# A change to a kernel

A Trainium2 kernel in raw Bass. Each change is traced through the code before it is run; then its result is given, and at the end why.

## The inputs

The reference program's inputs, by name, type and shape:

~~~text
L0_attn_x: float32 [16, 1024, 256]
L0_attn_q_w: float32 [256, 256]
L0_attn_q_b: float32 [256]
L0_attn_k_w: float32 [256, 256]
L0_attn_k_b: float32 [256]
L0_attn_v_w: float32 [256, 256]
L0_attn_v_b: float32 [256]
L0_attn_o_w: float32 [256, 256]
L0_attn_o_b: float32 [256]
L0_ffn_w_gate: float32 [704, 256]
L0_ffn_w_up: float32 [704, 256]
L0_ffn_w_down: float32 [256, 704]
L0_c: float32 [16, 256]
L0_wmod: float32 [256, 1536]
~~~

## The kernel

This version passes the check below. Parts that the changes do not touch are left out, as marked.

~~~python
import math
from contextlib import ExitStack
import concourse.bass as bass
from concourse import mybir
ALU = mybir.AluOpType
ACT = mybir.ActivationFunctionType
AX = mybir.AxisListType
F32 = mybir.dt.float32
BF16 = mybir.dt.bfloat16
I32 = mybir.dt.int32
U32 = mybir.dt.uint32
P = 128
BANK = 512
B, S, D = 16, 1024, 256
H, HD = 16, 16
G = 4
NG = H // G
T = S // P
C = D // P
FF = 704
FH = FF // 2
GU = 2 * FF // P
FC = -(-FF // P)
BLOCK = 16
EPS = 1e-5
SPLIT = 6 * HD
KS = SPLIT + 6
KT = KS + 3
Q_PARTS = (0, 0, 0, 1, 1, 2)
K_PARTS = (0, 1, 2, 0, 1, 0)
VW = HD + 1
MASKED = -3.0e38
MAGIC = 1.5 * 2.0 ** 22
BELOW = 1.0 - 2.0 ** -24
RSQRT_GUESS = float(0x5F3759DF)
UNITS = (("q", 0), ("k", 0), ("q", 1), ("k", 1))
PART_SLOT = (0, 1, 2, 0)
P_SLOTS = 3
NPAIR = T // 2
JOBS = NPAIR + T
STEPS = [(kt, c) for kt in range(T) for c in range(2) if c == 1 or kt < T // 2]
NS = len(STEPS)
DIAGONAL = [s for s, (kt, c) in enumerate(STEPS) if c == kt // (T // 2)]
def span(s):
    kt, c = STEPS[s]
    q0 = max(kt * P, c * BANK)
    return q0, (c + 1) * BANK - q0
class Plan:
    SPAN = 215.0
    RINGS = {"A": ("PE", "ACT"), "D": ("PE", "DVE"), "Q": ("DVE", "POOL")}
    def __init__(self):
        self.jobs, self.order = {}, {e: [] for e in ("PE", "ACT", "DVE", "POOL", "SP")}
    def add(self, engine, event, cost, due, *after, lag=0.06, ring=None, takes=None, lock=None):
        self.jobs[engine, event] = (cost, due, [a for a in after if a], lag, ring, takes, lock)
    def settle(self):
        done, free = {}, {e: 0.0 for e in self.order}
        filled = {r: [] for r in self.RINGS}
        emptied = {r: 0 for r in self.RINGS}
        gone = {r: [] for r in self.RINGS}
        held = None
        left = dict(self.jobs)
        while left:
            best = None
            for key, (cost, due, after, lag, ring, takes, lock) in left.items():
                if any(a in left for a in after):
                    continue
                t = max([free[key[0]]] + [done[a] for a in after if a in done])
                if ring:
                    n = len(filled[ring])
                    if n - emptied[ring] >= 2:
                        continue
                    if n >= 2:
                        t = max(t, gone[ring][n - 2])
                    if ring == "A" and held is not None and (lock is None or lock[0] != held):
                        continue
                if takes and filled[takes][emptied[takes]:emptied[takes] + 1] != [key[1]]:
                    continue
                rank = (max(t, free[key[0]] + 0.05), due)
                if best is None or rank < best[0]:
                    best = (rank, key, t)
            assert best, sorted(left)[:20]
            _, key, t = best
            cost, due, after, lag, ring, takes, lock = left.pop(key)
            engine, event = key
            free[engine] = t + cost
            done[key] = t + cost + lag
            self.order[engine].append(event)
            if ring:
                filled[ring].append(event)
                if lock:
                    held = None if lock[1] else lock[0]
            if takes:
                emptied[takes] += 1
                gone[takes].append(done[key])
        self.length = max(free.values())
        self.rings = filled
        return self
def plan(here, prev, nxt):
    p = Plan()
    L = p.SPAN
    def pe(event, cost, due, *after, ring, on, takes_cost, then=(), lock=None):
        p.add("PE", event, cost, due, *after, lag=0.22, ring=ring, lock=lock)
        p.add(on, event, takes_cost, due, ("PE", event), *then, takes=ring)
    def follow(name, *event):
        return (name, event) if (name, event) in p.jobs else None
    if prev:
# ... lines 107 to 150 left out
        last, n = None, 0
# ... lines 152 to 178 left out
                pe(("TR", c, hf), 0.45, 0.08 * L + c, ("DVE", ("N3", 0)), ("DVE", ("N3", 1)), ("PE", ("O", NPAIR - 1)) if prev else None,
                   ring="A", on="ACT", takes_cost=0.8)
        last = None
        for u in range(4):
            for hf in range(2):
                due = (0.12 + 0.12 * u) * L
                pe(("U", u, hf), 1.73, due, ("ACT", ("TR", 0, hf)), ("ACT", ("TR", 1, hf)), last, ring="A", on="ACT", takes_cost=0.7,
                   then=(("POOL", ("SPL", u - 2)),) if u >= 2 else ())
                last = ("PE", ("U", u, hf))
            p.add("POOL", ("SPL", u), 6.4, due, ("ACT", ("U", u, 0)), ("ACT", ("U", u, 1)), ("POOL", ("SPL", u - 1)) if u else None,
                  *((("SP", ("MOVE", 0, g)) for g in (0, 1)) if u == 3 else ()))
        for u, g in ((0, 0), (1, 0), (0, 1), (1, 1), (2, 2), (3, 2), (2, 3), (3, 3)):
            p.add("SP", ("MOVE", u, g), 3.9, (g + 1) * L / NG, ("POOL", ("SPL", u)),
                  ("PE", ("T", g, NS - 1, G - 1)) if here else None,
                  ("SP", ("TOP", g + 1)) if here and g + 1 < NG else None, lag=6.0)
        for v in range(2):
            pe(("V", v), 3.45, L, ("ACT", ("TR", 0, 1)), ("ACT", ("TR", 1, 1)), ("ACT", ("T", NG - 1, NS - 1, G - 1)) if here else None,
               ("PE", ("V", 0)) if v else None, ring="D", on="DVE", takes_cost=1.25,
               then=(("PE", ("PV", NG - 1, NS - 1)),) if here else ())
    last, n = None, 0
    for g in range(1 if here else NG, (NG if nxt else NG - 1) + 1):
        for i in range(G):
            for qt in range(T):
                w = (qt + 1) * P
                due = L * n / (NG * G * T) - 8.0 if here else 10.0
                pe(("S", g, i, qt), 0.42e-3 * w + 0.02, due, last, *((("SP", ("MOVE", u, 0)) for u in (0, 1)) if g == NG else ()),
                   ring="D", on="DVE", takes_cost=0.2 + 1.042e-3 * w,
                   then=(("DVE", ("SM", g - 1)),) if (i, qt) == (0, 0) and ("DVE", ("SM", g - 1)) in p.jobs else ())
                last = ("PE", ("S", g, i, qt))
                n += 1
        p.add("DVE", ("SM", g), 1.4, due, ("DVE", ("S", g, G - 1, T - 1)), follow("DVE", "MT", g - 1))
        pe(("MT", g), 0.07, due, ("DVE", ("SM", g)), ring="D", on="DVE", takes_cost=0.25)
        p.add("SP", ("TOP", g), 0.7, due - 30.0, ("DVE", ("MT", g)), lag=4.0)
    return p.settle()
SETUP = ([("CT",)] + [("MM", n) for n in range(3)] + [("MC",)]
         + [("WT", n) for n in range(-(-GU // 2))] + [("WD", m, k) for m in range(C) for k in range(2)])
SETUP_A = [e for e in SETUP if e[0] in ("CT", "MC", "WT", "WD")]
SETUP_D = [e for e in SETUP if e[0] == "MM"]
PLANS = {"start": plan(False, False, True), "first": plan(True, False, True), "each": plan(True, True, True),
         "last": plan(True, True, False), "tail": plan(False, True, False)}
ROUNDS = B - 2
class Ring:
    def __init__(self, name):
        jobs = {s: list(PLANS[s].rings[name]) for s in PLANS}
        jobs["start"] = (SETUP_A if name == "A" else SETUP_D) + jobs["start"]
        self.places = {s: {e: n for n, e in enumerate(jobs[s])} for s in jobs}
        self.bases, n = {}, 0
        for s in jobs:
            self.bases[s] = n
            n += len(jobs[s]) * (ROUNDS if s == "each" else 1)
        assert len(jobs["each"]) % 2 == 0
        self.per = len(jobs["each"])
        self.at("start", 0)
    def at(self, section, i):
        self.place, self.base, self.i = self.places[section], self.bases[section], i if section == "each" else 0
        return self
    def number(self, event):
        return self.base + self.place[event]
    def index(self, event):
        return self.i * self.per + self.number(event)
    def slot(self, event):
        return self.number(event) % 2
STEP_COST = {"O": 2, "LR": 11, "XA": 2, "XR": 3, "XQ": 3, "HR": 3, "HQ": 3, "N1": 2, "N2": 11, "SM": 3, "ON": 1}
class Tally:
    def __init__(self):
        self.n, self.base, self.i, self.each = 0, 0, 0, 0
    def at(self, section, i):
        self.base += self.n + (self.each * (ROUNDS - 1) if section == "last" else 0)
        self.n, self.i = 0, i if section == "each" else 0
        self.each = sum(STEP_COST.get(e[0], 0) for e in PLANS["each"].order["DVE"])
        return self
    def up(self):
        self.n += 1
    def now(self):
        return self.i * self.each + (self.base + self.n)
def hold(eng, passed, sem, value):
    eng.wait_ge(sem, value)
    if not isinstance(value, int):
        eng.sem_inc(passed, 1)
LAST_TURN = {s: [[e for e in PLANS[s].order["ACT"] if e[0] == "TR" and e[2] == hf][-1] for hf in range(2)]
             for s in PLANS if ("TR", 0, 0) in PLANS[s].order["ACT"]}
def adaln_block(nc, x, wq, bq, wk, bk, wv, bv, wo, bo, w_gu, w_down, cond, w_mod, out):
    start_slope = 2.0 ** (-8.0 / H)
    slopes = [start_slope * start_slope ** i for i in range(H)]
    rows_dram = nc.dram_tensor("rows_dram", (B, 4 * D), F32).ap()
    with ExitStack() as ctx:
        def sb(name, shape, dt=F32):
            return ctx.enter_context(nc.sbuf_tensor(name, shape, dt))
        def sem(name):
            return ctx.enter_context(nc.semaphore(name))
        d_ring = ctx.enter_context(nc.psum_tensor("d_ring", [P, 2, 2 * BANK], F32))
        a_ring = ctx.enter_context(nc.psum_tensor("a_ring", [P, 2, BANK], F32))
        o_acc = ctx.enter_context(nc.psum_tensor("o_acc", [P, 2 * BANK], F32))
        qa = [sb(f"qa{g}", [P, G, S], BF16) for g in range(NG)]
        ka = [sb(f"ka{g}", [P, G, S], BF16) for g in range(NG)]
# ... lines 274 to 279 left out
        qk = [xa_flat[:, n * S:(n + 1) * S] for n in range(2)]
        xr = sb("xr", [P, T, D])
        featT = sb("featT", [P, C, S])
        oT = sb("oT", [P, S])
        otok = sb("otok", [P, T, D])
        ga_row = sb("ga_row", [P, D])
        ffn_rows = sb("ffn_rows", [P, 3, D])
        cb_row, sb_row, gb_row = (ffn_rows[:, n, :] for n in range(3))
        obg = sb("obg", [P, D])
        xb = [sb(f"xb{n}", [P, 2 * D]) for n in range(2)]
        xqT = [sb(f"xqT{n}", [P, C, 2 * P]) for n in range(2)]
        hid = [sb(f"hid{n}", [P, FC * P]) for n in range(2)]
        tm = [sb(f"tm{n}", [P, FF]) for n in range(2)]
        hqT = [sb(f"hqT{n}", [P, FC, P]) for n in range(2)]
        delta = [sb(f"delta{n}", [P, D]) for n in range(2)]
        wqT, wkT, wvT, woT, wog = (sb(n, [P, C, D]) for n in ("wqT", "wkT", "wvT", "woT", "wog"))
        wguT = sb("wguT", [P, C, 2 * FF])
        wdT = sb("wdT", [P, FC, D])
        bqc, bkc = sb("bqc", [P, C]), sb("bkc", [P, C])
        bv_row, bo_row = sb("bv_row", [P, D]), sb("bo_row", [P, D])
        modc = sb("modc", [P, 2 * C, B])
        mask = sb("mask", [P, S], BF16)
        maskT = sb("maskT", [P, P], BF16)
        ident, identb = sb("ident", [P, P]), sb("identb", [P, P], BF16)
        stats = sb("stats", [P, T, 6])
        mv, rs = ([sb(f"{n}{k}", shape) for k in range(2)] for n, shape in (("mv", [P, T, 2]), ("rs", [P, T])))
        ve, tn = sb("ve", [P, T]), sb("tn", [P, T])
        top = sb("top", [P, G * T])
        top_rest = sb("top_rest", [P, G * T])
        top_parts = sb("top_parts", [P, 3, G * T], BF16)
        topT = [sb(f"topT{n}", [3 * G * T, P], BF16) for n in range(2)]
        rden = [sb(f"rden{n}", [P, T, G]) for n in range(2)]
        amax, inv = ({k: sb(n + k, [P, w // BLOCK]) for k, w in (("X", 2 * D), ("H", FF))} for n in ("amax", "inv"))
        scales = {k: [sb(f"scale{k}{n}", [P, w // BLOCK]) for n in range(2)] for k, w in (("X", 2 * D), ("H", FF))}
        tiniest = sb("tiniest", [P, FF // BLOCK])
        w_mod_sb = qa[0][:, 0:3, :].rearrange("p a n -> p (a n)").bitcast(F32)
        w_mod_sb2 = qa[1][:, 0:3, :].rearrange("p a n -> p (a n)").bitcast(F32)
        wraw = xr[:, :, :].rearrange("p t f -> p (t f)")
        wraw2 = otok[:, :, :].rearrange("p t f -> p (t f)")
        c_sb = arena[0:B, 0:D]
        csT = arena[:, D:D + C * B].rearrange("p (c n) -> p c n", c=C)
        mod = arena[0:B, 2 * D:8 * D].rearrange("p (a f) -> p a f", a=6)
        gate_abs = arena[0:B, 8 * D:9 * D]
# ... lines 323 to 329 left out
        d_full, d_free = sem("d_full"), sem("d_free")
# ... lines 331 to 345 left out
        sp_passed, act_passed, pool_passed, dve_passed = (sem(n) for n in ("sp_passed", "act_passed", "pool_passed", "dve_passed"))
# ... lines 347 to 351 left out
        mod_ready, static_rows, wq_ready = (sem(n) for n in ("mod_ready", "static_rows", "wq_ready"))
        def d_slot(ring, event):
            return d_ring[:, ring.slot(event), :]
        def a_slot(ring, event):
            return a_ring[:, ring.slot(event), :]
        def quantised(section, p, event):
            jobs = [e for e in PLANS[section].order["DVE"] if e[0] in ("XQ", "HQ")]
            return p * JOBS + (jobs.index(event) + 1)
        def sections(eng, run):
            run("start", None, 0)
            run("first", 0, 0)
            with eng.Fori(0, ROUNDS) as i:
                run("each", i + 1, i)
            run("last", B - 1, 0)
            run("tail", B, 0)
        block = ctx.enter_context(nc.Block())
        @block.sync
        def _(sp):
# ... lines 370 to 382 left out
            for dst, src in ((bv_row, bv), (bo_row, bo)):
                sp.dma_start(dst[:, :], src.broadcast_to((P, D))).then_inc(w_in[2], 16)
            sp.wait_ge(tiny_set, 1)
            sp.dma_start(slope_col[SPLIT:KS, :], slope_row[0:1, 0:6, :]).then_inc(slope_in, 16)
            sp.dma_start(is_a[SPLIT:KS, :], slope_row[0:1, 6, 0:6]).then_inc(slope_in, 16)
            sp.dma_start(is_b[SPLIT:KS, :], slope_row[0:1, 7, 0:6]).then_inc(slope_in, 16)
            sp.wait_ge(mod_ready, 1)
            for n, src in enumerate((2, 4, 3, 5)):
# ... lines 391 to 398 left out
            def batch_tiles(a, b, r):
                return a[bass.ds(b, 1)].rearrange("o (t p) f -> p (o t) f", p=P)[:, 2 * r:2 * r + 2, :]
            def run(section, b, i):
# ... lines 402 to 405 left out
                for e in PLANS[section].order["SP"]:
                    kind = e[0]
                    if kind == "GROW":
                        if section != "first":
                            hold(sp, sp_passed, wog_ready, b)
                        sp.dma_start(ga_row[:, :], rows_dram[bass.ds(b, 1), 0:D].broadcast_to((P, D))).then_inc(ga_in, 16)
                    elif kind == "FROW":
                        if section != "first":
# ... lines 414 to 416 left out
                    elif kind == "XIN":
# ... lines 418 to 420 left out
                        else:
                            sp.wait_ge(a_full, Ring("A").at("start", 0).index(("WD", C - 1, 1)) + 1)
                        sp.dma_start(xr[:, 2 * r:2 * r + 2, :], batch_tiles(x, b, r)).then_inc(xr_in[r], 16)
                    elif kind == "OUT":
# ... lines 425 to 443 left out
                    elif kind == "TOP":
                        g = e[1]
                        hold(sp, sp_passed, d_free, Dr.index(("MT", g)) + 1)
                        sp.dma_start(qa[g % NG][KS:KT, :, :], topT[g % 2][:, :]).then_inc(top_in[g % NG], 16)
            sections(sp, run)
            for r in range(NPAIR):
# ... lines 450 to 452 left out
        def _(pe):
            A, Dr = Ring("A"), Ring("D")
            def open_a(e, *read):
                done = max([A.number(e) - 1] + [A.number(r) + 1 for r in read])
                if done > 0:
                    pe.wait_ge(a_free, A.i * A.per + done)
                return a_slot(A, e)
            def open_d(e):
                if Dr.number(e) >= 2:
                    pe.wait_ge(d_free, Dr.index(e) - 1)
                return d_slot(Dr, e)
            def setup():
                for e in SETUP:
# ... lines 466 to 473 left out
                    elif kind == "MM":
# ... lines 475 to 477 left out
                        for c, w in enumerate((w_mod_sb, w_mod_sb2)):
                            mm = pe.matmul(ps[0:B, 0:BANK], csT[:, c, :], w[:, e[1] * BANK:(e[1] + 1) * BANK],
                                           start=(c == 0), stop=(c == C - 1))
                        mm.then_inc(d_full, 1)
                    elif kind == "MC":
                        ps = open_a(e)
# ... lines 484 to 508 left out
            def run(section, b, i):
# ... lines 510 to 513 left out
                for e in PLANS[section].order["PE"]:
# ... lines 515 to 522 left out
                        mm = pe.matmul(ps[:, 0:w], ka[g][0:KT, h, kt * P:(kt + 1) * P], qa[g][0:KT, h, q0:q0 + w],
                                       start=True, stop=s not in DIAGONAL, skip_group_check=True)
                        if s in DIAGONAL:
                            mm = pe.matmul(ps[:, 0:P], identb[:, :], maskT[:, :], start=False, stop=True,
                                           skip_group_check=True)
                        mm.then_inc(a_full, 1)
                    elif kind == "PV":
                        _, g, s = e
                        kt, c = STEPS[s]
                        q0, w = span(s)
                        if s == 0:
                            if g == 0:
                                pe.wait_ge(va_ready, b + 1)
                            pe.wait_ge(o_free, (b * NG + g) * 2 + 2)
                        pe.wait_ge(a_free, A.index(("T", g, s, G - 1)) + 1)
                        for h in range(G):
                            mm = pe.matmul(o_acc[32 * h:32 * h + VW, q0:q0 + w], va[:, kt, g * G + h, :],
                                           probs[:, s % P_SLOTS, h, 0:w], start=(kt == 0),
                                           stop=(kt == (c + 1) * (T // 2) - 1), skip_group_check=True)
                        mm.then_inc(pv_done, 1)
                    elif kind == "S":
                        _, g, h, qt = e
                        w = (qt + 1) * P
                        ps = open_d(e)
                        if h == 0 and qt == 0:
                            gg = g % NG
                            for u in (2 * (gg // 2), 2 * (gg // 2) + 1):
                                pe.wait_ge(part_in[u, gg], (n if g == NG else b) * 96 + 96)
                        for a in range(0, w, BANK):
                            z = min(w, a + BANK)
                            mm = pe.matmul(ps[:, a:z], qa[g % NG][0:KS, h, qt * P:(qt + 1) * P],
                                           ka[g % NG][0:KS, h, a:z], start=True, stop=True)
                        mm.then_inc(d_full, 1)
                    elif kind == "MT":
                        ps = open_d(e)
                        pe.wait_ge(top_ready, (b * NG + e[1] if section != "start" else 0) + 1)
                        pe.transpose(ps[0:3 * G * T, 0:P // 2].bitcast(BF16),
                                     top_parts[:, :, :].rearrange("p a n -> p (a n)"), identb[:, :]).then_inc(d_full, 1)
                    elif kind == "ON":
                        ps = open_d(e)
                        pe.wait_ge(o_free, ((p if e[1] == NG - 1 else b) * NG + e[1]) * 2 + 4)
                        for t in range(T):
                            mm = pe.transpose(ps[:, t * P:(t + 1) * P], oT[:, t * P:(t + 1) * P], ident[:, :])
                        mm.then_inc(d_full, 1)
                    elif kind == "TR":
                        _, c, hf = e
                        ps = open_a(e)
                        pe.wait_ge(xn_ready, n * 2 + (hf + 1))
                        for t in range(4):
                            mm = pe.transpose(ps[:, t * P:(t + 1) * P], xa[:, 4 * hf + t, c * P:(c + 1) * P], ident[:, :])
                        mm.then_inc(a_full, 1)
                    elif kind == "U":
                        _, u, hf = e
# ... lines 576 to 582 left out
                    elif kind == "V":
                        ps = open_d(e)
                        pe.wait_ge(a_free, A.index(LAST_TURN[section][e[1]]) + 1)
                        for t in range(4):
                            for c in range(C):
                                mm = pe.matmul(ps[:, t * D:(t + 1) * D], featT[:, c, (4 * e[1] + t) * P:(4 * e[1] + t + 1) * P],
                                               wvT[:, c, :], start=(c == 0), stop=(c == C - 1))
                        mm.then_inc(d_full, 1)
                    elif kind == "OT":
                        _, c, hf = e
                        ps = open_a(e)
                        pe.wait_ge(d_free, Dr.index(("ON", NG - 1)) + 1)
                        for t in range(4):
                            mm = pe.transpose(ps[:, t * P:(t + 1) * P], otok[:, 4 * hf + t, c * P:(c + 1) * P], ident[:, :])
                        mm.then_inc(a_full, 1)
                    elif kind == "O":
# ... lines 599 to 603 left out
                        for j in range(2):
                            t = 2 * e[1] + j
                            for c in range(C):
                                mm = pe.matmul(ps[:, j * D:(j + 1) * D], featT[:, c, t * P:(t + 1) * P], wog[:, c, :],
                                               start=(c == 0), stop=(c == C - 1))
                        mm.then_inc(d_full, 1)
                    elif kind == "XT":
                        r = e[1]
# ... lines 612 to 619 left out
                    elif kind in ("GA", "UP"):
# ... lines 621 to 628 left out
                        else:
                            ps = open_d(e)
                            for k in range(2):
                                for c in range(C):
                                    mm = pe.matmul(ps[:, k * BANK:k * BANK + FH], src[:, c, :],
                                                   wguT[:, c, FF + k * FH:FF + (k + 1) * FH],
                                                   start=(c == 0), stop=(c == C - 1))
                            mm.then_inc(d_full, 1)
                    elif kind == "HT":
                        _, t, k = e
# ... lines 639 to 644 left out
                    elif kind == "DN":
# ... lines 646 to 648 left out
                        for c in range(FC):
                            mm = pe.matmul(ps[:, 0:D], hqT[t % 2][:, c, :], wdT[:, c, :], start=(c == 0), stop=(c == FC - 1))
                        mm.then_inc(d_full, 1)
            pe.wait_ge(w_in[2], 16 * 8)
            setup()
            sections(pe, run)
        @block.scalar
        def _(act):
            A, Dr = Ring("A"), Ring("D")
            def setup():
                for e in SETUP_A:
# ... lines 660 to 665 left out
                    elif kind == "MC":
                        for g in range(NG):
                            act.wait_ge(pos_ready, 1)
                            act.wait_ge(ones_set, g + 1)
                            nc.scalar.copy(ka[g][SPLIT:KS, :, :],
                                           pos_a[SPLIT:KS, :].unsqueeze(1).broadcast_to((6, G, S))).then_inc(key_rows, 1)
                        act.wait_ge(a_full, full)
                        nc.scalar.copy(modc[:, :, :], ps[:, 0:2 * C * B].rearrange("p (c n) -> p c n", n=B)).then_inc(a_free, 1)
# ... lines 674 to 689 left out
            def run(section, b, i):
# ... lines 691 to 693 left out
                for e in PLANS[section].order["ACT"]:
                    kind = e[0]
                    if kind == "CO":
                        act.wait_ge(pv_done, (b * NG + (e[1] + 1)) * NS)
                        for c in range(2):
                            nc.scalar.copy(oT[:, c * BANK:(c + 1) * BANK], o_acc[:, c * BANK:(c + 1) * BANK]).then_inc(o_free, 1)
                        continue
                    ps = a_slot(A, e)
# ... lines 702 to 711 left out
                    elif kind == "TR":
# ... lines 713 to 715 left out
                        nc.scalar.activation(featT[:, c, hf * BANK:(hf + 1) * BANK], ps[:, :], ACT.Identity,
                                             bias=modc[:, C + c, at_n], scale=modc[:, c, at_n]).then_inc(a_free, 1)
                    elif kind == "U":
                        _, u, hf = e
# ... lines 720 to 724 left out
                        nc.scalar.activation(qk[u % 2][:, hf * BANK:(hf + 1) * BANK], ps[:, :], ACT.Identity,
                                             bias=bias[:, m:m + 1], scale=factor).then_inc(a_free, 1)
                    elif kind == "OT":
                        _, c, hf = e
                        act.wait_ge(a_full, full)
                        nc.scalar.copy(featT[:, c, hf * BANK:(hf + 1) * BANK], ps[:, :]).then_inc(a_free, 1)
                    elif kind == "XT":
                        act.wait_ge(a_full, full)
# ... lines 733 to 742 left out
                                       ps[:, 0:nch * P].rearrange("p (c n) -> p c n", n=P)).then_inc(a_free, 1)
            act.wait_ge(w_in[0], 48)
            nc.scalar.activation(c_sb[:, :], c_sb[:, :], ACT.Silu).then_inc(cs_ready, 1)
            act.wait_ge(w_in[2], 16 * 8)
            nc.scalar.mul(bqc[:, :], bqc[:, :], 1.0 / math.sqrt(HD)).then_inc(cs_ready, 1)
            act.wait_ge(cs_ready, 2)
            setup()
            act.wait_ge(o_clear, 1)
            act.sem_inc(o_free, 2)
            sections(act, run)
        @block.gpsimd
        def _(pool):
            A, Dr = Ring("A"), Ring("D")
            nc.gpsimd.memset(ident[:, :], 0.0).then_inc(mask_set, 1)
            nc.gpsimd.memset(identb[:, :], 0.0).then_inc(mask_set, 1)
            nc.gpsimd.memset(mask[:, :], 0.0).then_inc(mask_set, 1)
            nc.gpsimd.memset(maskT[:, :], 0.0).then_inc(mask_set, 1)
            pool.wait_ge(mask_set, 4)
            for m in (ident, identb):
                nc.gpsimd.affine_select(out=m[:, :], in_=m[:, :], compare_op=ALU.not_equal, fill=1.0, base=0,
                                        pattern=[[-1, P]], channel_multiplier=1).then_inc(ident_set, 1)
            nc.gpsimd.affine_select(out=mask[:, S - P:S], in_=mask[:, S - P:S], compare_op=ALU.is_ge, fill=MASKED, base=0,
                                    pattern=[[-1, P]], channel_multiplier=1).then_inc(ident_set, 1)
            nc.gpsimd.affine_select(out=maskT[:, :], in_=maskT[:, :], compare_op=ALU.is_ge, fill=MASKED, base=0,
                                    pattern=[[1, P]], channel_multiplier=-1).then_inc(ident_set, 1)
            nc.gpsimd.memset(wdT[:, FC - 1, :], 0.0).then_inc(pool_set, 1)
            for n, (dst, base, pattern) in enumerate(((pos_a, -S // 2, [[P, T], [0, P]]), (pos_b, 0, [[0, T], [1, P]]))):
                pool.wait_ge(pool_set, n + 1)
                nc.gpsimd.iota(dst[SPLIT:KS, :].rearrange("p (t n) -> p t n", t=T), pattern=pattern, base=base,
                               channel_multiplier=0, allow_small_or_imprecise_dtypes=True).then_inc(pool_set, 1)
            pool.wait_ge(pool_set, 3)
            nc.gpsimd.memset(ones[SPLIT:KS, :], 1.0).then_inc(pool_set, 1)
            pool.wait_ge(pool_set, 4)
            for g in range(NG):
                nc.gpsimd.memset(ka[g][SPLIT:KT, :, :], 1.0).then_inc(ones_set, 1)
                pool.wait_ge(ones_set, g + 1)
            for m in range(2):
                nc.gpsimd.memset(hid[m][:, FF:FC * P], 0.0).then_inc(pad_clear, 1)
            def split(u, n):
                dst = parts[PART_SLOT[u]]
                if u == 3:
                    for g in (0, 1):
                        pool.wait_ge(part_in[0, g], n * 96 + 96)
# ... lines 786 to 789 left out
                for hf in range(2):
                    hold(pool, pool_passed, a_free, A.index(("U", u, hf)) + 1)
                nc.gpsimd.tensor_scalar(dst[:, 0, :], qk[u % 2], 1.0, 1.0, ALU.mult, ALU.mult).then_inc(high_done, 1)
                pool.wait_ge(high_done, n * 4 + (u + 1))
                nc.gpsimd.tensor_tensor(qk[u % 2], qk[u % 2], dst[:, 0, :], ALU.subtract).then_inc(rest_done, 1)
                hold(pool, pool_passed, rest_done, n * 4 + (u + 1))
                nc.gpsimd.tensor_scalar(dst[:, 1, :], qk[u % 2], 1.0, 1.0, ALU.mult, ALU.mult).then_inc(mid_done, 1)
                pool.wait_ge(mid_done, n * 4 + (u + 1))
                nc.gpsimd.tensor_tensor(dst[:, 2, :], qk[u % 2], dst[:, 1, :], ALU.subtract).then_inc(split_done, 1)
            def run(section, b, i):
                A.at(section, i)
# ... lines 801 to 803 left out
                for e in PLANS[section].order["POOL"]:
# ... lines 805 to 807 left out
                    elif kind == "OB":
                        pool.wait_ge(ga_in, b * 16 + 16)
                        if section != "first":
                            pool.wait_ge(folded, b * NPAIR)
                        nc.gpsimd.tensor_tensor(obg[:, :], bo_row[:, :], ga_row[:, :], ALU.mult).then_inc(obg_ready, 1)
                    elif kind == "WG":
                        if section != "first":
                            pool.wait_ge(d_full, Dr.index(("O", NPAIR - 1)) + 1)
                        nc.gpsimd.tensor_tensor(wog[:, :, :], woT[:, :, :],
                                                ga_row[:, :].unsqueeze(1).broadcast_to((P, C, D)), ALU.mult).then_inc(wog_ready, 1)
                    elif kind == "FOLD":
                        t = 2 * e[1]
                        pool.wait_ge(obg_ready, b + 1)
                        pool.wait_ge(xr_in[e[1]], b * 16 + 16)
                        nc.gpsimd.tensor_tensor(xr[:, t:t + 2, :], xr[:, t:t + 2, :],
                                                obg[:, :].unsqueeze(1).broadcast_to((P, 2, D)), ALU.add).then_inc(folded, 1)
                    elif kind in ("XQ", "HQ"):
                        done = quantised(section, p, e)
# ... lines 826 to 829 left out
                        pool.wait_ge(rounded, done)
                        nc.gpsimd.tensor_tensor(u, u, m, ALU.subtract).then_inc(gridded, 1)
                        pool.wait_ge(gridded, done)
                        blocks = u.rearrange("p (n k) -> p n k", k=BLOCK)
                        nc.gpsimd.tensor_tensor(blocks, blocks, sc.unsqueeze(2).broadcast_to((P, w // BLOCK, BLOCK)),
                                                ALU.mult).then_inc(quant_done, 1)
                    elif kind == "RES":
                        t = e[1]
                        pool.wait_ge(d_free, Dr.index(("DN", t)) + 1)
                        nc.gpsimd.tensor_tensor(xr[:, t, :], xr[:, t, :], delta[t % 2][:, :], ALU.add).then_inc(x2_done, 1)
            sections(pool, run)
        @block.vector
        def _(dve):
            A, Dr = Ring("A"), Ring("D")
            steps = Tally()
            def step(ins, alone=False):
                ins.then_inc(vector_step, 1)
                steps.up()
                if alone:
                    hold(dve, dve_passed, vector_step, steps.now())
                else:
                    dve.wait_ge(vector_step, steps.now())
            def rsqrt(k):
                var, y = mv[k][:, :, 1], rs[k][:, :]
                v, a = ve[:, :], tn[:, :]
                step(nc.vector.tensor_scalar(v, var, EPS, None, ALU.add))
                step(nc.vector.tensor_scalar(y.bitcast(I32), v.bitcast(I32), -0.5, RSQRT_GUESS, ALU.mult, ALU.add))
                for _ in range(3):
                    step(nc.vector.tensor_tensor(a, y, y, ALU.mult))
                    step(nc.vector.scalar_tensor_tensor(out=a, in0=a, scalar=-0.5, in1=v, op0=ALU.mult, op1=ALU.mult))
                    step(nc.vector.scalar_tensor_tensor(out=y, in0=a, scalar=1.5, in1=y, op0=ALU.add, op1=ALU.mult))
            def moments(k, src, t0, n):
                for t in range(t0, t0 + n):
                    ins = nc.vector.bn_stats(stats[:, t, :], src[:, t, :])
                step(ins, alone=True)
                for t in range(t0, t0 + n):
                    ins = nc.vector.bn_aggr(mv[k][:, t, :], stats[:, t, :])
                step(ins)
            blocks = lambda ap: ap.rearrange("p (n k) -> p n k", k=BLOCK)
            spread = lambda ap: ap.unsqueeze(2).broadcast_to((P, ap.shape[-1], BLOCK))
            def block_scales(src, am, sc, iv):
                step(nc.vector.tensor_reduce(am, blocks(src), AX.X, ALU.max, apply_absolute_value=True))
                step(nc.vector.scalar_tensor_tensor(out=sc, in0=am, scalar=1.0 / 6.0, in1=tiniest[:, 0:am.shape[-1]],
                                                    op0=ALU.mult, op1=ALU.max))
                step(nc.vector.reciprocal(iv, sc))
            def round_to_grid(u, iv, m):
                step(nc.vector.scalar_tensor_tensor(out=blocks(u), in0=blocks(u), scalar=BELOW, in1=spread(iv),
                                                    op0=ALU.mult, op1=ALU.mult))
                step(nc.vector.tensor_scalar(m.bitcast(U32), u.bitcast(U32), 0x7F800000, None, ALU.bitwise_and))
                step(nc.vector.tensor_scalar(m, m, 1.0, MAGIC, ALU.max, ALU.mult))
                return nc.vector.tensor_tensor(u, u, m, ALU.add)
            def quantise(tile, n):
                nb = n // BLOCK
                m, am, sc, iv = tm[0][:, 0:n], amax["H"][:, 0:nb], scales["H"][0][:, 0:nb], inv["H"][:, 0:nb]
                block_scales(tile, am, sc, iv)
                step(round_to_grid(tile, iv, m))
                step(nc.vector.tensor_tensor(tile, tile, m, ALU.subtract))
                return nc.vector.tensor_tensor(blocks(tile), blocks(tile), spread(sc), ALU.mult)
            def run(section, b, i):
                A.at(section, i)
                Dr.at(section, i)
                steps.at(section, i)
                n = b + 1 if section != "start" else 0
                p = b - 1 if section != "start" else None
                for e in PLANS[section].order["DVE"]:
                    kind = e[0]
                    if kind == "S":
                        _, g, h, qt = e
                        w = (qt + 1) * P
                        ps = d_slot(Dr, e)[:, 0:w]
                        hold(dve, dve_passed, d_full, Dr.index(e) + 1)
                        nc.vector.tensor_tensor_reduce(out=ps, in0=ps, in1=mask[:, S - w:S], scale=1.0, scalar=MASKED,
                                                       op0=ALU.add, op1=ALU.max,
                                                       accum_out=top[:, h * T + qt:h * T + qt + 1]).then_inc(d_free, 1)
                    elif kind == "SM":
                        dve.wait_ge(d_free, Dr.index(("S", e[1], G - 1, T - 1)) + 1)
                        step(nc.vector.tensor_scalar(top_parts[:, 0, :], top[:, :], -1.0, None, ALU.mult))
                        step(nc.vector.scalar_tensor_tensor(out=top_rest[:, :], in0=top[:, :], scalar=-1.0, in1=top_parts[:, 0, :],
                                                            op0=ALU.mult, op1=ALU.subtract))
                        step(nc.vector.tensor_copy(top_parts[:, 1, :], top_rest[:, :]))
                        nc.vector.tensor_tensor(top_parts[:, 2, :], top_rest[:, :], top_parts[:, 1, :],
                                                ALU.subtract).then_inc(top_ready, 1)
                    elif kind == "MT":
                        g = e[1]
                        if g >= 2 and section != "start":
                            dve.wait_ge(top_in[g - 2], b * 16 + 16)
                        elif section not in ("start", "first"):
                            dve.wait_ge(top_in[NG - 1], b * 16)
                        dve.wait_ge(d_full, Dr.index(e) + 1)
                        nc.vector.tensor_copy(topT[g % 2][:, :],
                                              d_slot(Dr, e)[0:3 * G * T, 0:P // 2].bitcast(BF16)).then_inc(d_free, 1)
                    elif kind == "ON":
                        g = e[1]
                        o = d_slot(Dr, e).rearrange("p (t h w) -> p t h w", t=T, h=G)
                        dve.wait_ge(d_full, Dr.index(e) + 1)
                        rd = rden[g % 2][:, :, :]
                        step(nc.vector.reciprocal(rd, o[:, :, :, HD]))
                        dst = otok[:, :, g * G * HD:(g + 1) * G * HD].rearrange("p t (h w) -> p t h w", h=G)
                        nc.vector.tensor_tensor(dst, o[:, :, :, 0:HD], rd.unsqueeze(3).broadcast_to((P, T, G, HD)),
                                                ALU.mult).then_inc(d_free, 1)
                    elif kind == "N1":
                        dve.wait_ge(x_in, n * 16 + 16)
# ... lines 932 to 939 left out
                    elif kind == "V":
                        t = 4 * e[1]
                        if section != "start":
                            dve.wait_ge(pv_done, (b * NG + NG) * NS)
                        dve.wait_ge(d_full, Dr.index(e) + 1)
                        ps = d_slot(Dr, e).rearrange("p (t h w) -> p t h w", t=4, h=H)
                        for j in range(4):
                            ins = nc.vector.tensor_tensor(va[:, t + j, :, 0:HD], ps[:, j, :, :],
                                                          bv_row[:, :].rearrange("p (h w) -> p h w", h=H), ALU.add)
                        ins.then_inc(d_free, 1)
                        if e[1] == 1:
                            dve.wait_ge(d_free, Dr.index(e) + 1)
                            dve.sem_inc(va_ready, 1)
                    elif kind == "O":
                        r = e[1]
                        tile = xr[:, 2 * r:2 * r + 2, :]
                        dve.wait_ge(folded, p * NPAIR + (r + 1))
                        dve.wait_ge(d_full, Dr.index(e) + 1)
                        nc.vector.tensor_tensor(tile, d_slot(Dr, e)[:, 0:2 * D].rearrange("p (t f) -> p t f", t=2), tile,
                                                ALU.add).then_inc(d_free, 1)
                        dve.wait_ge(d_free, Dr.index(e) + 1)
                        moments(1, xr, 2 * r, 2)
                    elif kind == "LR":
# ... lines 963 to 980 left out
                    elif kind in ("XR", "HR"):
                        k = kind[0]
                        if kind == "HR":
                            dve.wait_ge(d_free, Dr.index(("UP", e[1])) + 1)
                        block_scales(xb[e[1] % 2][:, :] if k == "X" else hid[e[1] % 2][:, 0:FF],
                                     amax[k][:, :], scales[k][e[1] % 2][:, :], inv[k][:, :])
# ... lines 987 to 992 left out
                    elif kind == "UP":
                        t = e[1]
                        dve.wait_ge(a_free, A.index(("GA", t, 1)) + 1)
                        dve.wait_ge(d_full, Dr.index(e) + 1)
                        halves = lambda ap, w: ap.rearrange("p (k n) -> p k n", n=w)[:, :, 0:FH]
                        h1 = halves(hid[t % 2][:, 0:FF], FH)
                        nc.vector.tensor_tensor(h1, h1, halves(d_slot(Dr, e), BANK), ALU.mult).then_inc(d_free, 1)
                    elif kind == "DN":
                        t = e[1]
                        if t >= 2:
                            dve.wait_ge(x2_done, p * T + (t - 1))
                        dve.wait_ge(d_full, Dr.index(e) + 1)
                        nc.vector.tensor_tensor(delta[t % 2][:, :], d_slot(Dr, e)[:, 0:D], gb_row, ALU.mult).then_inc(d_free, 1)
                assert steps.n == sum(STEP_COST.get(e[0], 0) for e in PLANS[section].order["DVE"])
            for k in range(3):
# ... lines 1008 to 1024 left out
            nc.vector.scalar_tensor_tensor(out=pos_a[SPLIT:KS, :], in0=pos_a[SPLIT:KS, :], scalar=is_a[SPLIT:KS, :],
                                           in1=pos_b[SPLIT:KS, :], op0=ALU.mult, op1=ALU.add).then_inc(pos_ready, 1)
            for n in range(3):
                e = ("MM", n)
                dve.wait_ge(d_full, Dr.index(e) + 1)
                nc.vector.tensor_copy(mod[:, 2 * n:2 * n + 2, :],
                                      d_slot(Dr, e)[0:B, 0:BANK].rearrange("p (a f) -> p a f", a=2)).then_inc(d_free, 1)
# ... lines 1032 to 1062 left out
def f32(v):
    import numpy as np
    return float(np.float32(v))
def bf16(v):
    if v == 0:
        return 0.0
    m, e = math.frexp(v)
    return math.ldexp(round(m * 256), e - 8)
def kernel(**inputs):
# ... lines 1072 to 1074 left out
    def turned(w):
        return np.ascontiguousarray(w.T)
    def by_dim(a):
        return np.ascontiguousarray(a.reshape(a.shape[:-1] + (NG, G, HD)).swapaxes(-1, -2).reshape(a.shape))
    def column(v):
        return np.ascontiguousarray(v.reshape(C, P).T)
# ... lines 1081 to 1092 left out
    args = [nc.dram_tensor(k, v.shape, mybir.dt.from_np(v.dtype), kind="ExternalInput").ap() for k, v in arrays.items()]
    args.append(nc.dram_tensor("out_x", (B, S, D), F32, kind="ExternalOutput").ap())
# ... lines 1095 to 1098 left out
~~~

## The check

Each version is built for the chip and then run in the instruction-level simulator with its race detector on. The run must end, and the outputs must be finite and agree with the reference within bounds. A version can fail by a data race, a semaphore race, a deadlock, NaN or inf, wrong values, a read of memory that it has not written, or a refusal by the build. The simulator fills memory that was never written with NaN and refuses most reads of bytes that still belong to an earlier tile. The race detector takes semaphore waits and drains, with what follows from them, as order. Queue order serves between TensorE's matmuls and transposes, except in the row-tile case below; on another engine it does not order a compute instruction's write after an earlier compute instruction's read, whatever the distance. It also counts as data races, when nothing orders them, two engines on one PSUM bank and 32-partition quadrant, reads included; two matmuls from different row tiles of one tiling mode into one bank and quadrant; and two Pool instructions in which different Q7 cores both read or both write the same 16 partitions, the cores being counted from each operand's start partition. A wait on an engine's compute instruction covers its earlier compute instructions. Most reads of SBUF or PSUM bytes last written under another tensor's name are refused, padding included.

## Change 1, to the kernel above

~~~diff
--- before.py
+++ after.py
@@ -40,7 +40,11 @@
 JOBS = NPAIR + T
 STEPS = [(kt, c) for kt in range(T) for c in range(2) if c == 1 or kt < T // 2]
 NS = len(STEPS)
+TILES = [(0, 0, 4), (1, 0, 4), (2, 0, 2), (2, 2, 2), (3, 0, 2), (3, 2, 2)] + [(qt, h, 1) for qt in range(4, T) for h in range(G)]
+NT = len(TILES)
 DIAGONAL = [s for s, (kt, c) in enumerate(STEPS) if c == kt // (T // 2)]
+def tile_pitch(heads, w):
+    return BANK if heads == 2 else w
 def span(s):
     kt, c = STEPS[s]
     q0 = max(kt * P, c * BANK)
@@ -197,16 +201,15 @@
                then=(("PE", ("PV", NG - 1, NS - 1)),) if here else ())
     last, n = None, 0
     for g in range(1 if here else NG, (NG if nxt else NG - 1) + 1):
-        for i in range(G):
-            for qt in range(T):
-                w = (qt + 1) * P
-                due = L * n / (NG * G * T) - 8.0 if here else 10.0
-                pe(("S", g, i, qt), 0.42e-3 * w + 0.02, due, last, *((("SP", ("MOVE", u, 0)) for u in (0, 1)) if g == NG else ()),
-                   ring="D", on="DVE", takes_cost=0.2 + 1.042e-3 * w,
-                   then=(("DVE", ("SM", g - 1)),) if (i, qt) == (0, 0) and ("DVE", ("SM", g - 1)) in p.jobs else ())
-                last = ("PE", ("S", g, i, qt))
-                n += 1
-        p.add("DVE", ("SM", g), 1.4, due, ("DVE", ("S", g, G - 1, T - 1)), follow("DVE", "MT", g - 1))
+        for j, (qt, _, heads) in enumerate(TILES):
+            w = (qt + 1) * P
+            due = L * n / (NG * sum(h * (q + 1) * P for q, _, h in TILES)) - 8.0 if here else 10.0
+            pe(("S", g, j), heads * (0.42e-3 * w + 0.08), due, last, *((("SP", ("MOVE", u, 0)) for u in (0, 1)) if g == NG else ()),
+               ring="D", on="DVE", takes_cost=0.2 + 1.042e-3 * w * heads,
+               then=(("DVE", ("SM", g - 1)),) if j == 0 and ("DVE", ("SM", g - 1)) in p.jobs else ())
+            last = ("PE", ("S", g, j))
+            n += heads * w
+        p.add("DVE", ("SM", g), 1.4, due, ("DVE", ("S", g, NT - 1)), follow("DVE", "MT", g - 1))
         pe(("MT", g), 0.07, due, ("DVE", ("SM", g)), ring="D", on="DVE", takes_cost=0.25)
         p.add("SP", ("TOP", g), 0.7, due - 30.0, ("DVE", ("MT", g)), lag=4.0)
     return p.settle()
@@ -298,7 +301,7 @@
         bqc, bkc = sb("bqc", [P, C]), sb("bkc", [P, C])
         bv_row, bo_row = sb("bv_row", [P, D]), sb("bo_row", [P, D])
         modc = sb("modc", [P, 2 * C, B])
-        mask = sb("mask", [P, S], BF16)
+        mask = sb("mask", [P, P], BF16)
         maskT = sb("maskT", [P, P], BF16)
         ident, identb = sb("ident", [P, P]), sb("identb", [P, P], BF16)
         stats = sb("stats", [P, T, 6])
@@ -541,17 +544,30 @@
                                            stop=(kt == (c + 1) * (T // 2) - 1), skip_group_check=True)
                         mm.then_inc(pv_done, 1)
                     elif kind == "S":
-                        _, g, h, qt = e
+                        _, g, j = e
+                        qt, h0, heads = TILES[j]
                         w = (qt + 1) * P
                         ps = open_d(e)
-                        if h == 0 and qt == 0:
+                        if j == 0:
                             gg = g % NG
                             for u in (2 * (gg // 2), 2 * (gg // 2) + 1):
                                 pe.wait_ge(part_in[u, gg], (n if g == NG else b) * 96 + 96)
-                        for a in range(0, w, BANK):
-                            z = min(w, a + BANK)
-                            mm = pe.matmul(ps[:, a:z], qa[g % NG][0:KS, h, qt * P:(qt + 1) * P],
-                                           ka[g % NG][0:KS, h, a:z], start=True, stop=True)
+                        for m in range(heads):
+                            for a in range(0, w, BANK):
+                                z = min(w, a + BANK)
+                                at = m * tile_pitch(heads, w) + a
+                                pe.matmul(ps[:, at:at + z - a], qa[g % NG][0:KS, h0 + m, qt * P:(qt + 1) * P],
+                                          ka[g % NG][0:KS, h0 + m, a:z], start=True, stop=z < w, skip_group_check=True)
+                        per = min(heads, BANK // tile_pitch(heads, w)) if heads > 1 else 1
+                        for m in range(0, heads, per):
+                            at = m * tile_pitch(heads, w) + w - P
+                            diagonal = ps[:, at:at + P]
+                            if per > 1:
+                                area = ps[:, m * w:(m + per) * w].rearrange("p (h k) -> p h k", h=per)
+                                diagonal = area[:, :, w - P:w]
+                            mm = pe.matmul(diagonal, identb[:, :],
+                                           mask[:, :].unsqueeze(1).broadcast_to((P, per, P)) if per > 1 else mask[:, :],
+                                           start=False, stop=True, skip_group_check=True)
                         mm.then_inc(d_full, 1)
                     elif kind == "MT":
                         ps = open_d(e)
@@ -761,7 +777,7 @@
             for m in (ident, identb):
                 nc.gpsimd.affine_select(out=m[:, :], in_=m[:, :], compare_op=ALU.not_equal, fill=1.0, base=0,
                                         pattern=[[-1, P]], channel_multiplier=1).then_inc(ident_set, 1)
-            nc.gpsimd.affine_select(out=mask[:, S - P:S], in_=mask[:, S - P:S], compare_op=ALU.is_ge, fill=MASKED, base=0,
+            nc.gpsimd.affine_select(out=mask[:, :], in_=mask[:, :], compare_op=ALU.is_ge, fill=MASKED, base=0,
                                     pattern=[[-1, P]], channel_multiplier=1).then_inc(ident_set, 1)
             nc.gpsimd.affine_select(out=maskT[:, :], in_=maskT[:, :], compare_op=ALU.is_ge, fill=MASKED, base=0,
                                     pattern=[[1, P]], channel_multiplier=-1).then_inc(ident_set, 1)
@@ -894,15 +910,18 @@
                 for e in PLANS[section].order["DVE"]:
                     kind = e[0]
                     if kind == "S":
-                        _, g, h, qt = e
+                        _, g, j = e
+                        qt, h0, heads = TILES[j]
                         w = (qt + 1) * P
                         ps = d_slot(Dr, e)[:, 0:w]
-                        hold(dve, dve_passed, d_full, Dr.index(e) + 1)
-                        nc.vector.tensor_tensor_reduce(out=ps, in0=ps, in1=mask[:, S - w:S], scale=1.0, scalar=MASKED,
-                                                       op0=ALU.add, op1=ALU.max,
-                                                       accum_out=top[:, h * T + qt:h * T + qt + 1]).then_inc(d_free, 1)
+                        if heads > 1:
+                            pitch = tile_pitch(heads, w)
+                            ps = d_slot(Dr, e)[:, 0:heads * pitch].rearrange("p (h k) -> p h k", h=heads)[:, :, 0:w]
+                        dve.wait_ge(d_full, Dr.index(e) + 1)
+                        tops = top[:, :].rearrange("p (h t) -> p h t", h=G)[:, h0:h0 + heads, qt]
+                        nc.vector.tensor_reduce(tops, ps, AX.X, ALU.max).then_inc(d_free, 1)
                     elif kind == "SM":
-                        dve.wait_ge(d_free, Dr.index(("S", e[1], G - 1, T - 1)) + 1)
+                        dve.wait_ge(d_free, Dr.index(("S", e[1], NT - 1)) + 1)
                         step(nc.vector.tensor_scalar(top_parts[:, 0, :], top[:, :], -1.0, None, ALU.mult))
                         step(nc.vector.scalar_tensor_tensor(out=top_rest[:, :], in0=top[:, :], scalar=-1.0, in1=top_parts[:, 0, :],
                                                             op0=ALU.mult, op1=ALU.subtract))
~~~

### Trace

1. The hunks, in order.
- `TILES`, `NT` = 6 + 16 = 22 and `tile_pitch` are added.
- `plan`: S jobs become `("S", g, j)`, 22 per group instead of 32; `SM` follows `("S", g, NT - 1)`. The plan order and the D ring numbers change.
- `mask` shrinks to `[P, P]` bf16.
- PE "S": several heads go into one `d_ring` slot (2 banks, 1024 fp32 columns), then mask matmuls with `start=False`; the last one increments `d_full`.
- Pool: `affine_select` covers all of `mask`.
- DVE "S": `hold` becomes a plain `wait_ge(d_full)`; `tensor_tensor_reduce` becomes `tensor_reduce` into a strided view of `top`.
- DVE "SM": the `d_free` wait names `NT - 1`.

2. Do the tiles fit the slot and stay inside banks?
- j=0, (0,0,4): w=128, pitch 128, `at` = 0, 128, 256, 384, all in bank 0.
- j=1, (1,0,4): w=256, pitch 256, `at` = 0, 256 in bank 0 and 512, 768 in bank 1.
- j=2,3, qt=2: w=384, pitch 512, columns 0:384 and 512:896.
- j=4,5, qt=3: w=512, columns 0:512 and 512:1024.
- j=6, qt=4: w=640, columns 0:512 and 512:640.
- j=21, qt=7: columns 0:512 and 512:1024.
No score matmul crosses a bank, and the highest column is 1023.

3. Do the mask matmuls land on the diagonals?
- j=0: `per` = min(4, 512//128) = 4. One matmul, `area` = 0:512, `area[:, :, 0:128]`, 512 columns, bank 0.
- j=1: `per` = min(4, 2) = 2. m=0 writes 128:256 and 384:512; m=2 has `area` 512:1024 and writes 640:768 and 896:1024.
- j=2: `per` = 1, `at` = 256 and 768. j=4: `at` = 384 and 896. j=6: `at` = 512. j=21: `at` = 896.
The addresses are right, and each output is at most 512 columns in one bank.

4. Does the mask add or overwrite? Every score matmul has `start=True`. The Trainium skill, "PSUM — Partial Sum Buffer", states that such a matmul clears the written-bits of the whole 2 KiB bank on the quadrants it writes, then sets those of its own columns. A later matmul without the flag adds where a bit is set and overwrites where it is clear, with no error raised. It also states that matmuls start and complete in program order. All outputs here cover 128 partitions.
- j=0: head 0 sets bits 0:128. Head 1 clears bank 0 and sets 128:256. Head 2 clears and sets 256:384. Head 3 clears and sets 384:512. The mask matmul then overwrites heads 0, 1, 2 with the mask (0 or -3e38) and adds only on head 3.
- j=1: head 1 clears head 0's bits in bank 0, and head 3 clears head 2's in bank 1. The mask overwrites 128:256 and 640:768, and adds on 384:512 and 896:1024.
- j=2..21: each bank receives one `start=True` matmul before its mask, so the mask adds.
The suspicion holds for j=0 and j=1. The `tile_pitch` of `BANK` protects only `heads == 2`.

5. What does `top` then hold? For qt=0 and heads 0 to 2 of each group, every row is the mask alone, so the maximum is 0. For qt=1 and heads 0 and 2, the maximum is the larger of 0 and the true maximum over keys 0:128. Five of the 32 columns of `top` per group differ from the true row maximum.

6. How far does the wrong `top` reach? `SM` splits `-top` into three bf16 parts, `MT` transposes them, and `TOP` loads them into `qa[g % NG][KS:KT]`. `ka[g][SPLIT:KT]` is set to 1.0 and only `SPLIT:KS` is rewritten. The "T" matmul contracts over `0:KT`, so each score is shifted by `-top` of its query. "T" recomputes scores and applies its own `maskT`, in `a_ring`. "ON" divides by `o[:, :, :, HD]`, so a shift per query cancels unless the exponent leaves the fp32 range. A wrong `top` is therefore a question of range, not of finite error.

7. What is the range? `pos_a` is an iota with `base=-S // 2` and step `P` per tile, so -512 for key tile 0 and -384 for tile 1. `pos_b` runs 0..127. Their combination goes into `ka[g][SPLIT:KS]`. Six slope rows and the selectors `is_a`, `is_b` give a bias of slope times (key position - 512), with no printed term for the query position. The lines that fill `slope_row`, the slope rows of `qa` and the exponential are left out; the bias is read from the printed iota, `slopes` and `KS = SPLIT + 6`.
The slopes are 2^(-(i+1)/2): 0.707, 0.5 and 0.354 for heads 0 to 2.
- Head 0, qt=0: keys 0..127 carry a bias from -362 to -272.
- Head 1: from -256 to -192.
- Head 2: from -181 to -136.
With `top` = 0 these are not lifted. The exponential reaches zero near -104 in fp32, so every probability of those rows is 0. The denominator is 0, `nc.vector.reciprocal(rd, o[:, :, :, HD])` gives inf, and the product 0 times inf puts NaN in `otok`. This occurs at g=0 of batch 0, on any schedule. Head 0 at qt=1 behaves alike: the bias is at most 0.707 × (255 - 512) = -182.

8. The new reduce. The input is one PSUM operand `[128, heads, w]` in fp32, read by DVE, which has PSUM access. The output `tops` is `[128, heads]` in SBUF with step 8. For `heads == 2` the view `[:, :, 0:w]` skips 384:512 and 896:1024 at qt=2, so only columns written in this job are read. The tiles cover qt 0 and 1 with four heads, qt 2 and 3 with two pairs, and qt 4 to 7 singly, so all 32 columns of `top` are written before `SM`.

9. Ring counts. Each S job still gives one `d_full` and one `d_free` increment. `open_d` waits for `d_free >= Dr.index(e) - 1`, which frees the slot used two jobs earlier. Section "each" runs g=1..4 and loses 4 × 10 = 40 jobs, so the even-length assert keeps its parity. `STEP_COST` has no "S" entry, and `Tally` is unchanged.

10. Does the write of `top` race with the previous `SM`? That `SM` reads `top` in its first two `step` calls, and each is followed by `dve.wait_ge(vector_step, ...)` before later DVE work. The read in `SM` waits for `d_free` of j=21, which covers the earlier reduces. Both directions are ordered by waits.

11. PE now reads `mask`. Pool writes it by `memset` and by an `affine_select` that increments `ident_set`. The later `maskT` select uses the same semaphore, and a wait on it would cover `mask`. PE's wait on `ident_set` lies in the left-out part of `setup`, so the first read in section "start" is not settled here.

12. The removed `hold`. It added `sem_inc(dve_passed)` after register-valued waits; no printed line waits on `dve_passed`. The wait on `d_full` remains with the same value. S jobs now carry one wait each, next to `MT` jobs whose waits are unchanged and `SM` jobs whose `d_free` wait names `NT - 1`. What the builder does with that is not stated in the Trainium skill. The reordered plan also moves jobs whose waits are partly left out.

13. Weighing. The cleared written-bits at j=0 and j=1 are certain on every schedule, and the simulator follows those bits. They set `top` to 0 where scores sit hundreds below zero, which ends in a zero denominator at the first "ON" of group 0. The items of steps 11 and 12 are only possible and rest on left-out lines. A pass would need the bias of step 7 to be small at low positions, which the `-S // 2` base contradicts. The forecast is inf and NaN on the way to the output.

Verdict before the run: it produces NaN or inf (chance of passing: 7 in 100).

### Result

The version produced NaN or inf.

~~~text
NonfiniteError: dt.float32@a_ring_set+512:[[1024, 128], [1, 512]]_acted has 1 nonfinite elements, 0.00152587890625%
~~~

## Trying a fix

Step 4 found this fault: `start=True` on each head clears the written-bits of a shared bank at j=0 and j=1. The message reports 1 nonfinite element of 128 × 512 (0.00152587890625%) in an activation on `a_ring` slot 1, offset 512; it names neither job nor head, so its link to step 7's zero denominator is only likely.

~~~diff
--- before.py
+++ after.py
@@ -558,5 +558,5 @@
                                 at = m * tile_pitch(heads, w) + a
                                 pe.matmul(ps[:, at:at + z - a], qa[g % NG][0:KS, h0 + m, qt * P:(qt + 1) * P],
-                                          ka[g % NG][0:KS, h0 + m, a:z], start=True, stop=z < w, skip_group_check=True)
+                                          ka[g % NG][0:KS, h0 + m, a:z], start=at % BANK == 0, stop=z < w, skip_group_check=True)
                         per = min(heads, BANK // tile_pitch(heads, w)) if heads > 1 else 1
                         for m in range(0, heads, per):
~~~

Only the first score matmul of each bank now clears the bits: `at` = 0 for j=0, and 0 and 512 for every other job. Later heads find their columns clear and overwrite, so each mask matmul adds and all 32 maxima are true. Counts, addresses and waits stay as they were. What remains is the order of the read of `mask` after `ident_set`, which rests on left-out lines, and a race that the early stop may have hidden; both look less likely than a pass. Chance of passing: 85 in 100.

The patched version passed the check.

The run confirms that one `start=True` score matmul per bank removes the failure. The patch cures the fault and keeps the packed tiles, the batched mask matmuls and `tensor_reduce`; it adds no wait and gives nothing up. No other printed place needs it. The try's "link to step 7's zero denominator is only likely" goes too far: that infinity would first arise in DVE's `reciprocal`, and the message names a ScalarE result, so it does not make that link likely. Not run on a chip.

## Why change 1 failed

The Trainium skill, "PSUM — Partial Sum Buffer", gives the rule that decides the case: a `start=True` matmul clears the written-bits of its whole bank on the quadrants it writes, and a `start=False` matmul overwrites where the bit is clear. In the kernel before the change each slot held one head, each bank received one `start=True` matmul per job, and DVE added `mask`.

The trace and the try weighed only underflow as the route to the message; overflow is another. At qt=0 the affected `top` is 0, and at qt=1 it is the larger of 0 and the maximum over keys 0:128. A true maximum above that value leaves score minus `top` positive in "T". The nonfinite ScalarE result is likely the left-out exponential overflowing past about 88; the message names no head or tile, and the lines that would prove this route are left out.

By the same page a chip would also overwrite the scores, without an error (not run).

The trace in hindsight. Step 4 decided it, and its overwritten columns recount correctly.

- Step 7's "every probability of those rows is 0", with NaN after `reciprocal`, rested on left-out lines and is not shown by the run.
- Step 13's "ends in a zero denominator at the first "ON" of group 0" is not what the run reported. It stopped on a ScalarE result from `a_ring`, likely an overflow from a `top` that was too low, a direction the trace never tested.
- Step 13's "where scores sit hundreds below zero" is false as a general statement. Heads 0 to 2 of every group are hit, and step 7 worked out group 0 alone; by its own reading head 12 has a slope of 2^(-6.5), about 0.011, and a bias no lower than about -6.

The patched version keeps the `mask` read and the plain `wait_ge(d_full)`, which settles the doubts of steps 11 and 12 for the simulator.

To carry over. When several `start=True` outputs are packed into one PSUM bank, follow the written-bits matmul by matmul up to each `start=False` matmul. For a wrong softmax maximum, test overflow as well as underflow.
